# A change to a kernel

A Trainium2 kernel in raw Bass. Each change is traced through the code before it is run; then its result is given, and at the end why.

## The inputs

From the reference program:

~~~python
kernel_name = 'mk_macaron_d1_jaxref_r8_1f7e15'
_drawn_inputs = setup_inputs
def setup_inputs(seed: int=0):
    np.random.seed(seed)
    _w = jnp.asarray
    def _L0_attn_setup():
        import jax, jax.numpy as jnp
        import numpy as np
        from math import log2, floor
        HEADS = 16
        DIM_HEAD = 64
        SCALE = DIM_HEAD ** (-0.5)
        def _get_slopes(heads):
            def pow2_slopes(n):
                start = 2 ** (-2 ** (-(log2(n) - 3)))
                return [start * start ** i for i in range(n)]
            if log2(heads).is_integer():
                return pow2_slopes(heads)
            c = 2 ** floor(log2(heads))
            return pow2_slopes(c) + pow2_slopes(2 * c)[0::2][:heads - c]
        key = jax.random.key(seed)
        k1, k2, k3 = jax.random.split(key, 3)
        b, n, dim = (2, 256, 128)
        inner = HEADS * DIM_HEAD
        x = jax.random.normal(k1, (b, n, dim), dtype=jnp.float32)
        w_qkv = jax.random.normal(k2, (dim, 3 * inner), dtype=jnp.float32) * dim ** (-0.5)
        w_out = jax.random.normal(k3, (inner, dim), dtype=jnp.float32) * inner ** (-0.5)
        b_out = jnp.zeros((dim,), dtype=jnp.float32)
        return {'x': x, 'w_qkv': w_qkv, 'w_out': w_out, 'b_out': b_out}
    _L0_attn_in = _L0_attn_setup()
    def _L0_ffn_setup():
        import jax, jax.numpy as jnp
        import numpy as np
        import math
        BETA = 0.9
        THRESHOLD = 1.0
        NUM_STEPS = 5
        ALPHA = 2.0
        @jax.custom_vjp
        def spike_fn(u):
            return (u > 0).astype(u.dtype)
        def _spike_fwd(u):
            return (spike_fn(u), u)
        def _spike_bwd(u, g):
            s = jnp.pi / 2.0 * ALPHA * u
            return (g * (ALPHA / 2.0) / (1.0 + s * s),)
        spike_fn.defvjp(_spike_fwd, _spike_bwd)
        key = jax.random.key(seed)
        k1, k2, k3 = jax.random.split(key, 3)
        n_embd = 128
        x = jax.random.normal(k1, (4, 256, n_embd), dtype=jnp.float32)
        W_fc = jax.random.normal(k2, (4 * n_embd, n_embd), dtype=jnp.float32) / math.sqrt(n_embd)
        W_proj = jax.random.normal(k3, (n_embd, 4 * n_embd), dtype=jnp.float32) / math.sqrt(4 * n_embd)
        return {'x': x, 'W_fc': W_fc, 'W_proj': W_proj}
    _L0_ffn_in = _L0_ffn_setup()
    _d = {'L0_attn_x': _L0_attn_in['x'], 'L0_attn_w_qkv': _L0_attn_in['w_qkv'], 'L0_attn_w_out': _L0_attn_in['w_out'], 'L0_attn_b_out': _L0_attn_in['b_out'], 'L0_ffn_W_fc': _L0_ffn_in['W_fc'], 'L0_ffn_W_proj': _L0_ffn_in['W_proj']}
    _x0 = _d['L0_attn_x']
    _d['L0_attn_x'] = jax.random.normal(jax.random.fold_in(jax.random.key(seed), 1), (16, 512, 128), dtype=_x0.dtype)
    del _x0
    return _d
def setup_inputs(seed=0):
    import zlib
    import numpy as np
    out = dict(_drawn_inputs(seed))
    spreads = {'L0_attn_b_out': (0.0, 0.1)}
    factors = {}
    for name, (base, spread) in spreads.items():
        noise = np.random.default_rng([zlib.crc32(name.encode()), seed]).standard_normal(out[name].shape)
        drawn = base * np.exp(spread * noise) if base else spread * noise
        out[name] = jnp.asarray(drawn.astype(out[name].dtype))
    for name, factor in factors.items():
        out[name] = (out[name] * factor).astype(out[name].dtype)
    return out
~~~

## The kernel

This version passes the check below. Parts that the changes do not touch are left out, as marked.

~~~python
from contextlib import ExitStack
import concourse.bass as bass
from concourse import mybir
ALU = mybir.AluOpType
ACT = mybir.ActivationFunctionType
F32 = mybir.dt.float32
F32R = mybir.dt.float32r
P = 128
B, N, C = 16, 512, 128
HEADS, DH = 16, 64
F = 4 * C
NT = N // P
FC = F // P
PAIRS = HEADS // 2
INNER = HEADS * DH
SCALE = DH ** -0.5
EPS = 1e-5
BETA, THRESHOLD, STEPS = 0.9, 1.0, 5
SLOPES = [2.0 ** (-0.5 * (h + 1)) for h in range(HEADS)]
MASKED = 3.0e38
TILES = [[(1, 3)], [(1, 2)], [(0, 3)], [(0, 2)], [(1, 1), (0, 1)], [(1, 0), (0, 0)]]
BEATS = len(TILES)
SEG = {hi: n for n, hi in enumerate(x for t in TILES for x in t)}
SEG_TILE = {hi: k for k, t in enumerate(TILES) for hi in t}
WIDTH = [(i + 1) * P for i in range(NT)]
PCOL = [sum(WIDTH[i + 1:]) for i in range(NT)]
# ... lines 27 to 44 left out
SIDE = [
# ... lines 46 to 49 left out
    (2, 4, "y1", 1, 1), (2, 4, "out", 2, -1), (2, 5, "v", 0, 0),
    (3, 0, "q", 0, 0), (3, 1, "out", 3, -1), (3, 2, "k", 0, 0), (3, 4, "v", 1, 0),
    (4, 0, "k", 0, 0), (4, 0, "q", 0, 0), (4, 3, "t3", 0, -1), (4, 4, "v", 0, 0), (4, 4, "fc3", 0, -1),
    (4, 5, "v", 1, 0),
    (5, 0, "q", 0, 0), (5, 1, "k", 0, 0), (5, 3, "fc3", 1, -1), (5, 4, "fc3", 2, -1), (5, 4, "fc3", 3, -1),
    (6, 0, "k", 0, 0), (6, 1, "y3", 0, -1), (6, 1, "y3", 1, -1), (6, 1, "q", 0, 0), (6, 3, "t2", 0, 1),
# ... lines 56 to 61 stand in the diff
LN2 = dict(stats=(5, 4), aggregate=(6, 0), rstd=(6, 1), normalise=(6, 1))
LN3 = dict(stats=(3, 2), aggregate=(3, 3), rstd=(3, 4), normalise=(3, 4))
def macaron_kernel(nc: bass.Bass, x, w_qkv, w_out, b_out, w_fc, w_proj, out):
    ctx = ExitStack()
    with ctx:
        def sb(name, shape, dt=F32):
            return ctx.enter_context(nc.sbuf_tensor(name, shape, dt))
        def sem(name):
            return ctx.enter_context(nc.semaphore(name))
        banks = [ctx.enter_context(nc.psum_tensor(f"bank{i}", [P, 512], F32)) for i in range(8)]
        score_bank, turn_bank, pv_bank, side_bank = banks[0:3], banks[3:5], banks[5], banks[6:8]
# ... lines 73 to 76 left out
        alibi = sb("alibi", [P, HEADS, N])
        wq_hi = sb("wq_hi", [P, INNER], F32R)
        wq_lo = sb("wq_lo", [P, INNER], F32R)
        wk_hi = sb("wk_hi", [P, INNER], F32R)
        wk_lo = sb("wk_lo", [P, INNER], F32R)
        wv_hi = sb("wv_hi", [P, INNER], F32R)
        wv_lo = sb("wv_lo", [P, INNER], F32R)
        wo = sb("wo", [P, PAIRS, C])
        wfc_hi = sb("wfc_hi", [P, F], F32R)
        wfc_lo = sb("wfc_lo", [P, F], F32R)
        wproj = sb("wproj", [P, FC, C])
        bias = sb("bias", [P, C])
        x_in = sb("x_in", [P, 2, NT, C])
        x1b = sb("x1b", [P, 2, NT, C])
        x1 = sb("x1", [P, NT, C])
        x2 = sb("x2", [P, NT, C])
        x3 = sb("x3", [P, NT, C])
        xn = sb("xn", [P, NT, C])
        stats = sb("stats", [P, 3, NT, 6])
# ... lines 96 to 98 left out
        xf_hi = sb("xf_hi", [P, N], F32R)
        xf_lo = sb("xf_lo", [P, N], F32R)
        xa_hi = sb("xa_hi", [P, 2, N], F32R)
        xa_lo = sb("xa_lo", [P, 2, N], F32R)
        hid = sb("hid", [P, FC, N])
# ... lines 104 to 107 left out
        queries = sb("queries", [P, 2, 2, 2, N], F32R)
        q_hi, q_lo = queries[:, :, :, 0, :], queries[:, :, :, 1, :]
        keys = sb("keys", [P, 2, 2, N], F32R)
        k_lo = sb("k_lo", [P, N], F32R)
        vals = sb("vals", [P, 2, NT, 4 * DH])
        negsc = sb("negsc", [P, 3, N])
        negmax = sb("negmax", [P, 2, 8])
        sums = sb("sums", [P, 2, 8])
        rsum = sb("rsum", [P, 2, 8])
# ... lines 117 to 122 stand in the diff
        s_wfc, s_wproj, s_wqkv, s_wo, s_stored = (sem(n) for n in ("s_wfc", "s_wproj", "s_wqkv", "s_wo", "s_stored"))
        s_keys = [[sem(f"s_keys_{n}{h}") for h in range(2)] for n in ("even", "odd")]
        s_twice = [[sem(f"s_twice_{n}{h}") for h in range(2)] for n in ("even", "odd")]
        s_xin = [sem("s_xin_even"), sem("s_xin_odd")]
        s_const, s_const0, s_dist0, s_wT = (sem(n) for n in ("s_const", "s_const0", "s_dist0", "s_wT"))
        s_wfc_hi, s_wfc_lo, s_wproj_out, s_whi, s_wlo, s_alibi = (
            sem(n) for n in ("s_wfc_hi", "s_wfc_lo", "s_wproj_out", "s_whi", "s_wlo", "s_alibi"))
        s_scores, s_biased, s_exp, s_rsum, s_norm = (sem(n) for n in ("s_scores", "s_biased", "s_exp", "s_rsum", "s_norm"))
        s_turned, s_turned_out, s_pv, s_att = (sem(n) for n in ("s_turned", "s_turned_out", "s_pv", "s_att"))
        s_q, s_qhi, s_qlo, s_k, s_khi, s_klo, s_v, s_vals = (
            sem(n) for n in ("s_q", "s_qhi", "s_qlo", "s_k", "s_khi", "s_klo", "s_v", "s_vals"))
        s_fc, s_relu, s_hid, s_y, s_ysb, s_spk = (
            {w: sem(f"{n}{w}") for w in (1, 3)} for n in ("s_fc", "s_relu", "s_hid", "s_y", "s_ysb", "s_spk"))
        s_stats, s_mv, s_ve, s_rstd, s_xn, s_xT, s_xhi, s_xlo = (
# ... lines 137 to 142 stand in the diff
                eng.wait_ge(semaphore, value)
        def tile_no(b, p, k):
            return b * (PAIRS * BEATS) + (p * BEATS + k + 1)
        def turn_no(b, p, t):
# ... lines 147 to 156 stand in the diff
            return (len(TRUNS) * p + t) % TRING
        def score_col(k, n):
            return n * 2 * P
        def v_no(b, q, i):
            return b * PAIRS + (2 * q + i + 1)
        def before(b, p, back):
            return (b, p - back) if p >= back else (b - 1, p - back + PAIRS)
        def exists(b, p):
            return not isinstance(b, int) or (0 <= b < B)
# ... lines 166 to 172 stand in the diff
                return s_xlo[int(kind[1])], b + 1
            if kind in ("fc1", "fc3"):
                return s_relu[int(kind[2])], b * FC + (i + 1)
            if kind in ("y1", "y3"):
                return s_ysb[int(kind[1])], b * 2 + (i + 1)
            return s_x2, b * NT + (i + 1)
# ... lines 179 to 208 left out
        def _(sp):
            xt = x.rearrange("b (t p) c -> b p t c", p=P)
            ot = out.rearrange("b (t p) c -> b p t c", p=P)
            def load_x(b, par):
                wait(sp, s_x1, b - 1)
                sp.dma_start(x_in[:, par, :, :], xt[b] if isinstance(b, int) else
                             xt[bass.ds(b, 1)].rearrange("b p t c -> (b p) t c")).then_inc(s_xin[par], 16)
            def store_x(b):
                wait(sp, s_x3, b + 1)
                sp.dma_start(ot[b] if isinstance(b, int) else
                             ot[bass.ds(b, 1)].rearrange("b p t c -> (b p) t c"), x3[:, :, :]).then_inc(s_stored, 16)
            def place(b, p):
# ... lines 221 to 234 stand in the diff
                    sp.dma_start(queries[low, par, 0, :, :].bitcast(F32),
                                 queries[top, par, 0, :, :].bitcast(F32)).then_inc(s_twice[par][0], 16)
                def top_keys():
                    sp.wait_ge(s_keys[par][1], keys_no(b, p, 1))
                    sp.dma_start(keys[low, par, 0, :].bitcast(F32), k_lo[top, :].bitcast(F32)).then_inc(s_keys[par][0], 16)
                if q_first(p):
                    low_queries()
                    low_keys()
                    top_queries()
                    top_keys()
                else:
                    low_keys()
                    low_queries()
                    top_keys()
                    top_queries()
            def slots(b, par, last):
# ... lines 251 to 255 left out
                if not isinstance(b, int) or b > 0:
                    store_x(b - 1)
            load_x(0, 0)
            sp.dma_start(fc_raw.rearrange("p (t c) -> p t c", c=C), w_fc.rearrange("(t p) c -> p t c", p=P)).then_inc(s_wfc, 16)
            sp.dma_start(proj_raw, w_proj).then_inc(s_wproj, 16)
            sp.dma_start(w_raw, w_qkv).then_inc(s_wqkv, 16)
# ... lines 262 to 285 stand in the diff
                rows = slice(i * P, (i + 1) * P)
                width = max(WIDTH[i], 2 * P)
                for n, (h, _) in enumerate(TILES[k]):
                    dst = score_bank[k % 3][:, score_col(k, n):score_col(k, n) + width]
                    pe.matmul(dst, q_hi[:, p % 2, h, rows], keys[:, p % 2, h, 0:width], start=True, stop=False)
                    mm = pe.matmul(dst, q_lo[:, p % 2, h, rows], keys[:, p % 2, h, 0:width], start=False, stop=True)
# ... lines 292 to 305 left out
            def pv(b, p, j):
                tiles = [place_of(h, j) for h in range(2)]
                pe.wait_ge(s_turned_out, turn_no(b, p, max(t for t, _ in tiles)))
                if j == PVORDER[0]:
                    pe.wait_ge(s_vals, v_no(b, p // 2, 1))
                    wait(pe, s_att, pair_no(b, p - 1))
                for h in range(2):
                    t, col = tiles[h]
                    width = (NT - j) * P
                    mm = pe.matmul(pv_bank[h * DH:(h + 1) * DH, j * P:N],
                                   vals[:, (p // 2) % 2, j, (p % 2) * P + h * DH:(p % 2) * P + (h + 1) * DH],
                                   probT[:, turn_slot(p, t), col:col + width], start=(j == PVORDER[0]),
                                   stop=(j == PVORDER[-1]), skip_group_check=True)
# ... lines 319 to 328 stand in the diff
                    cols = slice(q * 4 * DH, (q + 1) * 4 * DH)
                    mm = product3(dst[:, n * 4 * DH:(n + 1) * 4 * DH], xa_hi[:, par, rows], xa_lo[:, par, rows],
                                  wv_hi[:, cols], wv_lo[:, cols])
                mm.then_inc(s_v, 1)
            def norm_turn(dst, w, b):
                pe.wait_ge(s_xn[w], b + 1)
                for t in range(NT):
                    mm = pe.transpose(dst[:, t * P:(t + 1) * P], xn[:, t, :], ident[:, :])
# ... lines 337 to 345 stand in the diff
                    for t in range(2):
                        rows = slice((2 * half + t) * P, (2 * half + t + 1) * P)
                        mm = pe.matmul(dst[:, t * C:(t + 1) * C], hid[:, i, rows], wproj[:, i, :],
                                       start=(i == 0 and t == 0), stop=(i == FC - 1), skip_group_check=True)
                mm.then_inc(s_y[w], 1)
            def out_tile(dst, t, b, par):
                pe.wait_ge(s_att, pair_no(b, PAIRS - 1))
# ... lines 353 to 362 left out
            def side(n, kind, i, off, b, s, par, last):
                if last:
                    wait(pe, *last)
                dst = side_bank[n % 2][:, :]
                b, par = b + off, (par + off) % 2
                if kind in "qk":
                    qk_tile(dst, kind, b, (s + 1) % PAIRS, par)
                elif kind == "v":
                    v_tile(dst, s // 2, i, par)
                elif kind in ("t1", "t2", "t3"):
                    norm_turn(dst, int(kind[1]), b)
                elif kind in ("fc1", "fc3"):
                    fc_tile(dst, int(kind[2]), i, b)
                elif kind in ("y1", "y3"):
# ... lines 377 to 382 stand in the diff
            def slot(b, s, par, offsets, between=None):
                t_of, pv_of = before(b, s, 1), before(b, s, 2)
                for k in range(BEATS):
                    if exists(b, s):
# ... lines 387 to 400 left out
            def chain(b, names, users=None):
                tiles = [(n, s, kind, i) for n, (s, _, kind, i, off) in enumerate(SIDE) if kind in names]
                users = dict(users or {})
                for n, s, kind, i in tiles:
                    side(n, kind, i, 0, b, s, b % 2, users.get(n % 2))
                    users[n % 2] = freed(kind, i, b, s)
                return users
            def head():
                pe.wait_ge(s_const, 2)
                for ready, raw, bank in ((s_wfc, fc_raw, score_bank[0]), (s_wproj, proj_raw, score_bank[1])):
                    pe.wait_ge(ready, 16)
# ... lines 412 to 430 stand in the diff
                    if k == 0:
                        pe.wait_ge(s_att, pair_no(b, PAIRS - 3))
                        wait(pe, s_biased, tile_no(b, PAIRS - 1, BEATS - 1))
                        for n in range(2):
                            wait(pe, *last_user(len(SIDE) - (len(SIDE) - n) % 2, b, (-1, 0)))
                    if k < NT:
                        last_out(k, range(PAIRS - 2), par)
                slot(B, 0, B % 2, (), early)
                slot(B, 1, B % 2, ())
                pe.wait_ge(s_att, pair_no(b, PAIRS - 1))
# ... lines 441 to 447 stand in the diff
            def bias_wait(b, p, k):
                dve.wait_ge(s_scores, tile_no(b, p, k))
            def bias_max(b, p, k):
                col = 0
                for n, (h, i) in enumerate(TILES[k]):
                    src = score_bank[k % 3][:, score_col(k, n):score_col(k, n) + WIDTH[i]]
                    ins = dve.tensor_tensor_reduce(negsc[:, k % 3, col:col + WIDTH[i]], src,
# ... lines 455 to 457 left out
                ins.then_inc(s_biased, 1)
            def recip(b, p, k):
                dve.wait_ge(s_exp, tile_no(b, p, k))
                cols = slice(SEG[TILES[k][0]], SEG[TILES[k][-1]] + 1)
                dve.reciprocal(rsum[:, p % 2, cols], sums[:, p % 2, cols]).then_inc(s_rsum, 1)
            def stats_of(w, src, b):
                for t in range(NT):
                    ins = dve.bn_stats(stats[:, w - 1, t, :], src[:, t, :])
                ins.then_inc(s_stats[w], 1)
            def aggregate(w, b):
                for t in range(NT):
                    ins = dve.bn_aggr(meanvar[:, w - 1, t, :], stats[:, w - 1, t, :])
                ins.then_inc(s_mv[w], 1)
            def normalise(w, src, b):
# ... lines 472 to 480 left out
                for t in range(NT):
                    ins = dve.tensor_scalar(xn[:, t, :], src[:, t, :], meanvar[:, w - 1, t, 0:1],
                                            rstd[:, w - 1, t:t + 1], ALU.subtract, ALU.mult)
                ins.then_inc(s_xn[w], 1)
            spike_ops = 3 * (STEPS - 1) + 1
            def spike_step(w, b, n, half=None):
                cols, made, base = slice(0, N), s_spk[w], (b - 1 if w == 1 else b) * spike_ops
                if half is not None:
                    cols = slice(half * N // 2, (half + 1) * N // 2)
                    made, base = s_spk_half[half], (0 if w == 1 else spike_ops)
                if n < 2:
                    dve.wait_ge(s_ysb[w], b * 2 + (1 if half == 0 else 2))
                else:
                    dve.wait_ge(made, base + (n if n % 3 != 1 else n - 1))
                mem, sign, fires = (ysb, 1.0, ALU.is_gt) if n < 3 else (negmem, -1.0, ALU.is_lt)
                if n == 0:
                    ins = dve.tensor_scalar(spikes[:, cols], mem[:, cols], THRESHOLD, None, fires)
                elif n % 3 == 0:
                    ins = dve.scalar_tensor_tensor(out=spikes[:, cols], in0=mem[:, cols], scalar=sign * THRESHOLD, in1=spikes[:, cols],
                                                   op0=fires, op1=ALU.add)
                elif n % 3 == 1:
                    ins = dve.scalar_tensor_tensor(out=drive[:, cols], in0=mem[:, cols], scalar=sign * BETA, in1=ysb[:, cols],
                                                   op0=ALU.mult, op1=ALU.add)
                else:
                    ins = dve.scalar_tensor_tensor(out=negmem[:, cols], in0=mem[:, cols], scalar=sign * THRESHOLD, in1=drive[:, cols],
                                                   op0=fires, op1=ALU.subtract)
                ins.then_inc(made, 1)
            def add_spikes(dst, src, w, b, done):
                dve.wait_ge(s_spk[w], (b if w == 1 else b + 1) * spike_ops)
# ... lines 510 to 525 stand in the diff
                dve.wait_ge(s_x1, b + 1)
                stats_of(2, x1, b)
                dve.tensor_tensor(x1b[:, par, :, :], x1[:, :, :],
                                  bias[:, :].rearrange("p (t c) -> p t c", t=1).to_broadcast([P, NT, C]), ALU.add).then_inc(s_x1b, 1)
            def residual2(src, t, b, par):
                dve.wait_ge(s_out, b * NT + (t + 1))
                if t == 0:
                    dve.wait_ge(s_x1b, b + 1)
                dve.tensor_tensor(x2[:, t, :], src[:, 0:C], x1b[:, par, t, :], ALU.add).then_inc(s_x2, 1)
            def stats3(b):
                dve.wait_ge(s_x2, b * NT + NT)
                stats_of(3, x2, b)
            def finish3(b):
                wait(dve, s_stored, b * 16)
                add_spikes(x3[:, :, :], x2[:, :, :], 3, b, s_x3)
            def low_half(n, kind, i, b, s, par):
# ... lines 542 to 552 stand in the diff
                    dve.tensor_tensor(k_lo[:, :], src, keys[:, p % 2, 0, :].bitcast(F32), ALU.subtract).then_inc(s_klo, 1)
                elif kind in ("t1", "t2", "t3"):
                    w = int(kind[1])
                    dve.wait_ge(s_xhi[w], b + 1)
                    hi, lo = (xa_hi[:, par, :], xa_lo[:, par, :]) if w == 2 else (xf_hi[:, :], xf_lo[:, :])
                    dve.tensor_tensor(lo, src, hi.bitcast(F32), ALU.subtract).then_inc(s_xlo[w], 1)
                elif kind == "out":
                    residual2(src, i, b, par)
# ... lines 561 to 608 left out
            def head():
                dve.wait_ge(s_xin[0], 16)
                stats_of(1, x_in[:, 0, :, :], 0)
                dve.wait_ge(s_stats[1], 1)
                aggregate(1, 0)
                dve.wait_ge(s_wfc_hi, 1)
# ... lines 615 to 637 stand in the diff
                    slot(B, s, B % 2, ())
# ... lines 639 to 649 stand in the diff
        @block.scalar
        def _(act):
            def exps(b, p, k):
                act.wait_ge(s_biased, tile_no(b, p, k))
# ... lines 654 to 657 left out
                for h, i in TILES[k]:
                    seg = SEG[h, i]
                    ins = act.activation(prob[:, p % 2, h, PCOL[i]:PCOL[i] + WIDTH[i]], negsc[:, k % 3, col:col + WIDTH[i]],
# ... lines 661 to 663 left out
                ins.then_inc(s_exp, 1)
            def turned_out(b, p, t):
# ... lines 666 to 668 left out
                act.copy(probT[:, turn_slot(p, t), :], turn_bank[(len(TRUNS) * p + t) % 2][:, :]).then_inc(s_turned_out, 1)
            def att_out(b, p, par):
                act.wait_ge(s_pv, pv_no(b, p, NT - 1))
                if p == 2:
                    wait(act, s_out, b * NT)
                act.copy(attT[:, att_at(p, par), :], pv_bank[:, :]).then_inc(s_att, 1)
            def high_half(n, kind, i, b, s, par):
                src = side_bank[n % 2][:, :]
# ... lines 677 to 683 stand in the diff
                    act.wait_ge(s_v, v_no(b, q, i))
                    wait(act, s_pv, pv_no(b, 2 * q - 3, NT - 1))
                    act.copy(vals[:, q % 2, 2 * i:2 * i + 2, :], src.rearrange("p (t n) -> p t n", t=2)).then_inc(s_vals, 1)
                elif kind in ("t1", "t2", "t3"):
                    w = int(kind[1])
                    act.wait_ge(s_xT[w], b + 1)
                    hi = xa_hi[:, par, :] if w == 2 else xf_hi[:, :]
                    if w == 1:
                        wait(act, s_fc[3], (b - 2) * FC)
                    if w == 3:
                        wait(act, s_fc[1], (b + 2) * FC + FC if not isinstance(b, int) else (min(b + 2, B - 1) + 1) * FC)
                    act.copy(hi, src).then_inc(s_xhi[w], 1)
                elif kind in ("fc1", "fc3"):
                    w = int(kind[2])
                    act.wait_ge(s_fc[w], b * FC + (i + 1))
                    if i == 0:
                        if w == 1:
                            wait(act, s_y[3], (b - 2) * 2)
                        else:
                            wait(act, s_y[1], (b + 3 if not isinstance(b, int) else min(b + 3, B)) * 2)
                    act.activation(hid[:, i, :], src, ACT.Relu).then_inc(s_relu[w], 1)
                elif kind in ("y1", "y3"):
                    w = int(kind[1])
                    act.wait_ge(s_y[w], b * 2 + (i + 1))
                    if w == 1:
                        wait(act, s_x3, b - 2)
                    else:
                        wait(act, s_x1, b + 3 if not isinstance(b, int) else min(b + 3, B))
                    act.copy(ysb[:, i * 2 * C:(i + 1) * 2 * C], src[:, 0:2 * C]).then_inc(s_ysb[w], 1)
# ... lines 713 to 726 left out
            def chain(b, names):
                for n, (s, _, kind, i, off) in enumerate(SIDE):
                    if kind in names:
                        high_half(n, kind, i, b, s, b % 2)
            def head():
                act.wait_ge(s_wT, 1)
# ... lines 733 to 746 stand in the diff
                    slot(B, s, B % 2, ())
                chain(B - 1, ("t3", "fc3", "y3"))
            run(act, slot, head, tail)
        @block.gpsimd
        def _(pool):
            def norm(b, p, k):
                pool.wait_ge(s_rsum, tile_no(b, p, k))
                for h, i in TILES[k]:
                    seg = SEG[h, i]
                    pr = prob[:, p % 2, h, PCOL[i]:PCOL[i] + WIDTH[i]]
                    ins = pool.tensor_tensor(pr, pr, rsum[:, p % 2, seg:seg + 1].to_broadcast([P, WIDTH[i]]), ALU.mult)
                ins.then_inc(s_norm, 1)
            def square(w, i, b):
                pool.wait_ge(s_relu[w], b * FC + (i + 1))
                pool.tensor_tensor(hid[:, i, :], hid[:, i, :], hid[:, i, :], ALU.mult).then_inc(s_hid[w], 1)
# ... lines 762 to 777 left out
            def head():
# ... lines 779 to 782 left out
                pool.memset(minus_half[:, :], -0.5).then_inc(s_const, 1)
                pool.wait_ge(s_const0, 1)
                pool.affine_select(out=ident[:, :], in_=ident[:, :], compare_op=ALU.not_equal, fill=1.0, base=0,
                                   pattern=[[-1, P]], channel_multiplier=1).then_inc(s_const, 1)
                pool.wait_ge(s_dist0, 1)
                pool.affine_select(out=dist, in_=dist, compare_op=ALU.is_ge, fill=MASKED, base=N - P,
# ... lines 789 to 803 stand in the diff
def kernel(**inputs):
    import numpy as _np
    import concourse.bacc as _bacc
    from concourse import mybir as _mybir
# ... lines 808 to 821 left out
~~~

## The check

Each version is built for the chip and then run in the instruction-level simulator with its race detector on. The run must end, and the outputs must be finite and agree with the reference within bounds. A version can fail by a data race, a semaphore race, a deadlock, NaN or inf, wrong values, a read of memory that it has not written, or a refusal by the build. The simulator fills memory that was never written with NaN and refuses most reads of bytes that still belong to an earlier tile. The race detector takes semaphore waits and drains, with what follows from them, as order. Queue order serves between TensorE's matmuls and transposes, except in the row-tile case below; on another engine it does not order a compute instruction's write after an earlier compute instruction's read, whatever the distance. It also counts as data races, when nothing orders them, two engines on one PSUM bank and 32-partition quadrant, reads included; two matmuls from different row tiles of one tiling mode into one bank and quadrant; and two Pool instructions in which different Q7 cores both read or both write the same 16 partitions, the cores being counted from each operand's start partition. A wait on an engine's compute instruction covers its earlier compute instructions. Most reads of SBUF or PSUM bytes last written under another tensor's name are refused, padding included.

## Change 1, to the kernel above

~~~diff
--- before.py
+++ after.py
@@ -56,6 +56,7 @@
     (6, 5, "v", 0, 0),
     (7, 0, "v", 1, 0), (7, 1, "q", 0, 1), (7, 2, "k", 0, 1),
 ]
+FIRST = [(1, "q"), (1, "k"), (0, "q"), (0, "k")]
 SPIKE1 = [(2, 5), (2, 5), (3, 0), (3, 1), (3, 4), (3, 4), (4, 4), (4, 4), (4, 4), (4, 4), (5, 0), (5, 3), (5, 4), (5, 4)]
 SPIKE3 = [(6, 3), (6, 3), (6, 3), (6, 5), (6, 5), (7, 0), (7, 1), (7, 1), (7, 2), (7, 3), (7, 3), (7, 5), (7, 5), (7, 5)]
 LN1 = dict(stats=(0, 1), aggregate=(0, 2), rstd=(0, 3), normalise=(0, 3))
@@ -117,6 +118,9 @@
         prob = sb("prob", [P, 2, 2, PHEAD])
         probT = sb("probT", [P, TRING, N])
         attT = sb("attT", [P, PAIRS + 2, N])
+        twice_view = queries[:, 1, :, :, :].rearrange("p h l n -> p (h l n)")
+        def weights_twice(kind, low, h):
+            return (("qk".index(kind) * 2 + low) * 2 + h) * P
         w_raw = prob[:, :, :, :].rearrange("p a h n -> p (a h n)")[:, 0:3 * INNER]
         dist = probT[:, 5, :]
         fc_raw, proj_raw = probT[:, 0, :], probT[:, 1, :]
@@ -137,6 +141,8 @@
             {w: sem(f"{n}{w}") for w in (1, 2, 3)}
             for n in ("s_stats", "s_mv", "s_ve", "s_rstd", "s_xn", "s_xT", "s_xhi", "s_xlo"))
         s_spk_half = [sem("s_spk_first"), sem("s_spk_second")]
+        s_block_half = sem("s_block_half")
+        s_wtwice, s_dup, s_dup_hi, s_first = sem("s_wtwice"), sem("s_dup"), sem("s_dup_hi"), [sem("s_first0"), sem("s_first1")]
         s_out, s_x1, s_x1b, s_x2, s_x3 = (sem(n) for n in ("s_out", "s_x1", "s_x1b", "s_x2", "s_x3"))
         def wait(eng, semaphore, value):
             if not isinstance(value, int) or value > 0:
@@ -147,10 +153,12 @@
             return b * (PAIRS * len(TRUNS)) + (p * len(TRUNS) + t + 1)
         def pair_no(b, p):
             return b * PAIRS + (p + 1)
+        def qk_no(b, p):
+            return b * PAIRS + p
         def twice_no(b, p, h):
-            return (b * (PAIRS // 2) + (p // 2 + 1)) * (16, 32)[h]
+            return (b * (PAIRS // 2) + (p + 1) // 2) * (16, 32)[h]
         def keys_no(b, p, h):
-            return (b * (PAIRS // 2) + (p // 2 + 1)) * (16, 32)[h]
+            return (b * (PAIRS // 2) + (p + 1) // 2) * (16, 32)[h]
         def pv_no(b, p, n):
             return b * (PAIRS * NT) + (p * NT + n + 1)
         def turn_slot(p, t):
@@ -166,7 +174,7 @@
         def freed(kind, i, b, s):
             if kind in "qk":
                 p = (s + 1) % PAIRS
-                return (s_qlo if kind == "q" else s_klo), pair_no(b, p)
+                return ((s_qlo if kind == "q" else s_klo), qk_no(b, p)) if qk_no(b, p) > 0 else (s_first[0], 2)
             if kind == "v":
                 return s_vals, v_no(b, s // 2, i)
             if kind in ("t1", "t2", "t3"):
@@ -221,14 +229,14 @@
                 top, low = slice(0, DH), slice(DH, P)
                 par = p % 2
                 def low_queries():
-                    sp.wait_ge(s_qlo, pair_no(b, p))
+                    sp.wait_ge(s_qlo, qk_no(b, p))
                     for rows in (top, low):
                         sp.dma_start(queries[rows, par, 1, :, :].bitcast(F32),
                                      queries[low, par, 0, :, :].bitcast(F32)).then_inc(s_twice[par][1], 16)
                 def low_keys():
-                    sp.wait_ge(s_khi, pair_no(b, p))
+                    sp.wait_ge(s_khi, qk_no(b, p))
                     sp.dma_start(keys[top, par, 1, :].bitcast(F32), keys[low, par, 0, :].bitcast(F32)).then_inc(s_keys[par][1], 16)
-                    sp.wait_ge(s_klo, pair_no(b, p))
+                    sp.wait_ge(s_klo, qk_no(b, p))
                     sp.dma_start(keys[low, par, 1, :].bitcast(F32), k_lo[low, :].bitcast(F32)).then_inc(s_keys[par][1], 16)
                 def top_queries():
                     sp.wait_ge(s_twice[par][1], twice_no(b, p, 1))
@@ -262,24 +270,30 @@
             sp.dma_start(bias[:, :], b_out.rearrange("(a c) -> a c", a=1).to_broadcast([P, C])).then_inc(s_wo, 16)
             sp.dma_start(wo[:, :, :], w_out.rearrange("(m p) c -> p m c", p=P)).then_inc(s_wo, 16)
             load_x(1, 1)
-            place(0, 0)
             slots(0, 0, 2)
             for b in range(1, B - 3, 2):
                 for ahead in range(2):
                     slots(b + ahead, (1 + ahead) % 2, 2)
             for b in range(B - 3, B):
                 slots(b, b % 2, min(2, B - 1 - b))
-            store_x(B - 1)
-            sp.wait_ge(s_stored, 16 * B)
+            for half in range(2):
+                tiles = slice(half * NT // 2, (half + 1) * NT // 2)
+                sp.wait_ge(*((s_block_half, 2) if half == 0 else (s_x3, B)))
+                sp.dma_start(ot[B - 1][:, tiles, :], x3[:, tiles, :]).then_inc(s_stored, 16)
+            sp.wait_ge(s_stored, 16 * (B + 1))
         @block.tensor
         def _(pe):
-            def product3(dst, w_hi, w_lo, m_hi, m_lo):
+            def product3(dst, w_hi, w_lo, m_hi, m_lo, low_made=None):
                 pe.matmul(dst, w_hi, m_hi, start=True, stop=False)
-                pe.matmul(dst, w_hi, m_lo, start=False, stop=False)
-                return pe.matmul(dst, w_lo, m_hi, start=False, stop=True)
+                pe.matmul(dst, w_lo, m_hi, start=False, stop=False)
+                if low_made:
+                    pe.wait_ge(*low_made)
+                return pe.matmul(dst, w_hi, m_lo, start=False, stop=True)
             def scores(b, p, k, par):
                 first, i = TILES[k][0]
-                if i == NT - 1:
+                if i == NT - 1 and (b, p) == (0, 0):
+                    pe.wait_ge(s_first[first], 2)
+                elif i == NT - 1:
                     pe.wait_ge(s_twice[p % 2][first], twice_no(b, p, first))
                     pe.wait_ge(s_keys[p % 2][first], keys_no(b, p, first))
                 wait(pe, s_biased, tile_no(b, p, k - 3))
@@ -319,10 +333,11 @@
                 mm.then_inc(s_pv, 1)
             def qk_tile(dst, kind, b, p, par):
                 if p == 0:
-                    pe.wait_ge(s_xlo[2], b + 1)
+                    pe.wait_ge(s_xhi[2], b + 1)
                 hi, lo, done = (wq_hi, wq_lo, s_q) if kind == "q" else (wk_hi, wk_lo, s_k)
                 cols = slice(p * P, (p + 1) * P)
-                product3(dst, hi[:, cols], lo[:, cols], xa_hi[:, par, :], xa_lo[:, par, :]).then_inc(done, 1)
+                product3(dst, hi[:, cols], lo[:, cols], xa_hi[:, par, :], xa_lo[:, par, :],
+                         (s_xlo[2], b + 1) if p == 0 else None).then_inc(done, 1)
             def v_tile(dst, q, i, par):
                 for n in range(2):
                     rows = slice((2 * i + n) * P, (2 * i + n + 1) * P)
@@ -337,9 +352,10 @@
                 mm.then_inc(s_xT[w], 1)
             def fc_tile(dst, w, i, b):
                 if i == 0:
-                    pe.wait_ge(s_xlo[w], b + 1)
+                    pe.wait_ge(s_xhi[w], b + 1)
                 rows = slice(i * P, (i + 1) * P)
-                product3(dst, wfc_hi[:, rows], wfc_lo[:, rows], xf_hi[:, :], xf_lo[:, :]).then_inc(s_fc[w], 1)
+                product3(dst, wfc_hi[:, rows], wfc_lo[:, rows], xf_hi[:, :], xf_lo[:, :],
+                         (s_xlo[w], b + 1) if i == 0 else None).then_inc(s_fc[w], 1)
             def y_tile(dst, w, half, b):
                 for i in range(FC):
                     pe.wait_ge(s_hid[w], b * FC + (i + 1))
@@ -377,6 +393,7 @@
                     y_tile(dst, int(kind[1]), i, b)
                 else:
                     out_tile(dst, i, b, par)
+            first_bank = side_bank + turn_bank
             def keep_warm(count):
                 for _ in range(count):
                     pe.matmul(pv_bank[:, 0:P], ident[:, :], ident[:, :], start=True, stop=True)
@@ -412,19 +429,25 @@
                     for m in range(FC):
                         mm = pe.transpose(bank[:, m * P:(m + 1) * P], raw[:, m * P:(m + 1) * P], ident[:, :])
                     mm.then_inc(s_wT, 1)
+                    if bank is score_bank[0]:
+                        keep_warm(6)
+                chain(0, ("t1",))
+                keep_warm(5)
                 pe.wait_ge(s_wfc_lo, 1)
-                users = chain(0, ("t1", "fc1"))
+                users = chain(0, ("fc1",), {n % 2: freed("t1", 0, 0, 0) for n, x in enumerate(SIDE) if x[2] == "t1"})
                 pe.wait_ge(s_wproj_out, 1)
                 users = chain(0, ("y1",), users)
                 pe.wait_ge(s_x1, 1)
                 keep_warm(9)
                 users = chain(0, ("t2",), users)
-                pe.wait_ge(s_wlo, 2)
-                for n in range(len(SIDE) - 2, len(SIDE)):
-                    side(n, SIDE[n][2], 0, 0, 0, PAIRS - 1, 0, users.get(n % 2))
-                pe.wait_ge(s_wlo, 3)
-                pe.wait_ge(s_wo, 32)
-                keep_warm(14)
+                pe.wait_ge(s_xhi[2], 1)
+                for m, (h, kind) in enumerate(FIRST):
+                    if m < 2:
+                        pe.wait_ge(s_wtwice, 2 * m + 2)
+                        pe.wait_ge(*users[m])
+                    product3(first_bank[m][:, :], *[twice_view[:, c:c + P] for c in (weights_twice(kind, low, h) for low in range(2))], xa_hi[:, 0, :], xa_lo[:, 0, :],
+                             (s_xlo[2], 1) if m == 0 else None).then_inc(s_dup, 1)
+                keep_warm(6)
             def tail():
                 b, par = B - 1, (B - 1) % 2
                 def early(k):
@@ -441,7 +464,9 @@
                 for t in range(NT):
                     last_out(t, range(PAIRS - 2, PAIRS), par)
                 keep_warm(16)
-                chain(b, ("t3", "fc3", "y3"), {n: (s_x2, b * NT + NT) for n in range(2)})
+                users = chain(b, ("t3",), {n: (s_x2, b * NT + NT) for n in range(2)})
+                keep_warm(5)
+                chain(b, ("fc3", "y3"), users)
             run(pe, slot, head, tail)
         @block.vector
         def _(dve):
@@ -510,16 +535,19 @@
                 dve.scalar_tensor_tensor(out=dst, in0=spikes[:, :].rearrange("p (t c) -> p t c", c=C), scalar=0.5 / STEPS,
                                          in1=src, op0=ALU.mult, op1=ALU.add).then_inc(done, 1)
             def block_by_halves(dst, src, w, b, done):
-                for n in range(spike_ops):
-                    for half in range(2):
-                        spike_step(w, b, n, half)
+                lead = 5
+                for n in range(spike_ops + lead):
+                    if n < spike_ops:
+                        spike_step(w, b, n, 0)
+                    if n >= lead:
+                        spike_step(w, b, n - lead, 1)
                 for half in range(2):
                     tiles = slice(half * NT // 2, (half + 1) * NT // 2)
                     dve.wait_ge(s_spk_half[half], spike_ops * (1 if w == 1 else 2))
-                    ins = dve.scalar_tensor_tensor(
+                    dve.scalar_tensor_tensor(
                         out=dst[:, tiles, :], in0=spikes[:, half * N // 2:(half + 1) * N // 2].rearrange("p (t c) -> p t c", c=C),
-                        scalar=0.5 / STEPS, in1=src[:, tiles, :], op0=ALU.mult, op1=ALU.add)
-                ins.then_inc(done, 1)
+                        scalar=0.5 / STEPS, in1=src[:, tiles, :], op0=ALU.mult,
+                        op1=ALU.add).then_inc(s_block_half if half == 0 else done, 1)
             def finish1(b, par):
                 add_spikes(x1[:, :, :], x_in[:, par, :, :], 1, b, s_x1)
             def stats2(b, par):
@@ -542,11 +570,11 @@
                 src = side_bank[n % 2][:, :]
                 if kind == "q":
                     p = (s + 1) % PAIRS
-                    dve.wait_ge(s_qhi, pair_no(b, p))
+                    dve.wait_ge(s_qhi, qk_no(b, p))
                     dve.tensor_tensor(q_lo[:, p % 2, 0, :], src, q_hi[:, p % 2, 0, :].bitcast(F32), ALU.subtract).then_inc(s_qlo, 1)
                 elif kind == "k":
                     p = (s + 1) % PAIRS
-                    dve.wait_ge(s_khi, pair_no(b, p))
+                    dve.wait_ge(s_khi, qk_no(b, p))
                     bb, pp = before(b, p, 1)
                     for h in range(2):
                         wait(dve, s_keys[pp % 2][h], keys_no(bb, pp, h))
@@ -615,23 +643,38 @@
                 dve.tensor_tensor(wfc_lo[:, :], score_bank[0][:, :], wfc_hi[:, :].bitcast(F32), ALU.subtract).then_inc(s_wfc_lo, 1)
                 normalise(1, x_in[:, 0, :, :], 0)
                 low_half(number("t1"), "t1", 0, 0, 0, 0)
-                dve.wait_ge(s_const, 3)
-                for h in range(HEADS):
-                    ins = dve.tensor_scalar(alibi[:, h, :], dist, SLOPES[h], None, ALU.mult)
-                ins.then_inc(s_alibi, 1)
-                for m, (hi, lo) in enumerate(((wq_hi, wq_lo), (wk_hi, wk_lo), (wv_hi, wv_lo))):
+                for i in range(FC):
+                    dve.wait_ge(s_relu[1], i + 1)
+                    dve.tensor_tensor(hid[:, i, :], hid[:, i, :], hid[:, i, :], ALU.mult).then_inc(s_hid[1], 1)
+                def weights_low(m, hi, lo):
                     dve.wait_ge(s_whi, m + 1)
                     dve.scalar_tensor_tensor(out=lo[:, :], in0=w_raw[:, m * INNER:(m + 1) * INNER], scalar=-SCALE if m == 0 else 1.0,
                                              in1=hi[:, :].bitcast(F32), op0=ALU.mult, op1=ALU.subtract).then_inc(s_wlo, 1)
+                weights_low(0, wq_hi, wq_lo)
                 block_by_halves(x1[:, :, :], x_in[:, 0, :, :], 1, 0, s_x1)
-                dve.wait_ge(s_wo, 32)
-                stats2(0, 0)
+                dve.wait_ge(s_block_half, 1)
+                for t in range(NT):
+                    if t == NT // 2:
+                        dve.wait_ge(s_x1, 1)
+                    ins = dve.bn_stats(stats[:, 1, t, :], x1[:, t, :])
+                ins.then_inc(s_stats[2], 1)
                 dve.wait_ge(s_stats[2], 1)
                 aggregate(2, 0)
+                weights_low(1, wk_hi, wk_lo)
                 normalise(2, x1, 0)
                 low_half(number("t2"), "t2", 0, 0, 0, 0)
-                for n in range(len(SIDE) - 2, len(SIDE)):
-                    low_half(n, SIDE[n][2], 0, 0, PAIRS - 1, 0)
+                for m, (h, kind) in enumerate(FIRST):
+                    dve.wait_ge(s_dup_hi, m + 1)
+                    bank = (side_bank + turn_bank)[m]
+                    if kind == "q":
+                        ins = dve.tensor_tensor(q_lo[:, 0, h, :], bank[:, :], q_hi[:, 0, h, :].bitcast(F32), ALU.subtract)
+                    else:
+                        ins = dve.tensor_tensor(keys[DH:P, 0, h, :], bank[DH:P, :], keys[DH:P, 0, h, :].bitcast(F32), ALU.subtract)
+                    ins.then_inc(s_first[h], 1)
+                weights_low(2, wv_hi, wv_lo)
+                dve.wait_ge(s_wo, 32)
+                dve.tensor_tensor(x1b[:, 0, :, :], x1[:, :, :],
+                                  bias[:, :].rearrange("p (t c) -> p t c", t=1).to_broadcast([P, NT, C]), ALU.add).then_inc(s_x1b, 1)
                 dve.wait_ge(s_alibi, 1)
             def tail():
                 for s in range(2):
@@ -639,11 +682,18 @@
                 b = B - 1
                 for t in range(NT):
                     residual2(last_out_bank[t], t, b, b % 2)
-                stats3(b)
+                    if t > 0:
+                        dve.wait_ge(s_x2, b * NT + t)
+                        dve.bn_stats(stats[:, 2, t - 1, :], x2[:, t - 1, :])
+                dve.wait_ge(s_x2, b * NT + NT)
+                dve.bn_stats(stats[:, 2, NT - 1, :], x2[:, NT - 1, :]).then_inc(s_stats[3], 1)
                 dve.wait_ge(s_stats[3], b + 1)
                 aggregate(3, b)
                 normalise(3, x2, b)
                 low_half(number("t3"), "t3", 0, b, 0, b % 2)
+                for i in range(FC):
+                    dve.wait_ge(s_relu[3], b * FC + (i + 1))
+                    dve.tensor_tensor(hid[:, i, :], hid[:, i, :], hid[:, i, :], ALU.mult).then_inc(s_hid[3], 1)
                 wait(dve, s_stored, b * 16)
                 block_by_halves(x3[:, :, :], x2[:, :, :], 3, b, s_x3)
             run(dve, slot, head, tail)
@@ -677,7 +727,7 @@
                 if kind in "qk":
                     p = (s + 1) % PAIRS
                     dst, made, done = (q_hi, s_q, s_qhi) if kind == "q" else (keys, s_k, s_khi)
-                    act.wait_ge(made, pair_no(b, p))
+                    act.wait_ge(made, qk_no(b, p))
                     act.copy(dst[:, p % 2, 0, :], src).then_inc(done, 1)
                 elif kind == "v":
                     q = s // 2
@@ -733,14 +783,37 @@
                 act.copy(wfc_hi[:, :], score_bank[0][:, :]).then_inc(s_wfc_hi, 1)
                 act.wait_ge(s_wT, 2)
                 act.copy(wproj[:, :, :].rearrange("p t c -> p (t c)"), score_bank[1][:, :]).then_inc(s_wproj_out, 1)
+                def copy_twice(kind, low, weights):
+                    first = weights_twice(kind, low, 0)
+                    act.copy(twice_view[:, first:first + 4 * DH].rearrange("p (h a n) -> p h a n", h=2, a=2),
+                             weights[:, 0:2 * DH].bitcast(F32).rearrange("p (h a n) -> p h a n", h=2, a=1).to_broadcast([P, 2, 2, DH])
+                             ).then_inc(s_wtwice, 1)
                 chain(0, ("t1", "fc1"))
                 act.wait_ge(s_wqkv, 16)
                 act.mul(wq_hi[:, :], w_raw[:, 0:INNER], -SCALE).then_inc(s_whi, 1)
+                chain(0, ("y1",))
                 act.copy(wk_hi[:, :], w_raw[:, INNER:2 * INNER]).then_inc(s_whi, 1)
                 act.copy(wv_hi[:, :], w_raw[:, 2 * INNER:3 * INNER]).then_inc(s_whi, 1)
-                chain(0, ("y1", "t2"))
-                for n in range(len(SIDE) - 2, len(SIDE)):
-                    high_half(n, SIDE[n][2], 0, 0, PAIRS - 1, 0)
+                act.wait_ge(s_const, 3)
+                act.wait_ge(s_whi, 3)
+                copy_twice("q", 0, wq_hi)
+                for h in range(HEADS):
+                    if h == 2:
+                        act.wait_ge(s_wlo, 1)
+                        copy_twice("q", 1, wq_lo)
+                        copy_twice("k", 0, wk_hi)
+                    ins = act.mul(alibi[:, h, :], dist, SLOPES[h])
+                ins.then_inc(s_alibi, 1)
+                act.wait_ge(s_wlo, 2)
+                copy_twice("k", 1, wk_lo)
+                chain(0, ("t2",))
+                for m, (h, kind) in enumerate(FIRST):
+                    act.wait_ge(s_dup, m + 1)
+                    if kind == "q":
+                        ins = act.copy(q_hi[:, 0, h, :], (side_bank + turn_bank)[m][:, :])
+                    else:
+                        ins = act.copy(keys[:, 0, h, :], (side_bank + turn_bank)[m][:, :])
+                    ins.then_inc(s_dup_hi, 1)
                 act.wait_ge(s_wlo, 3)
             def tail():
                 for s in range(2):
@@ -789,15 +862,11 @@
                                    pattern=[[-1, N]], channel_multiplier=1).then_inc(s_const, 1)
                 pool.wait_ge(s_const, 1)
                 inverse_std(1, 0)
-                for i in range(FC):
-                    square(1, i, 0)
                 inverse_std(2, 0)
             def tail():
                 for s in range(2):
                     slot(B, s, B % 2, ())
                 inverse_std(3, B - 1)
-                for i in range(FC):
-                    square(3, i, B - 1)
             run(pool, slot, head, tail)
 _INS = ['L0_attn_x', 'L0_attn_w_qkv', 'L0_attn_w_out', 'L0_attn_b_out', 'L0_ffn_W_fc', 'L0_ffn_W_proj']
 _OUTS = [((16, 512, 128), 'float32')]
~~~

### Trace

1. Hunks in order.
- `FIRST` lists four head products.
- `twice_view` and `weights_twice` alias `queries[:, 1]`.
- New semaphores are `s_block_half`, `s_wtwice`, `s_dup`, `s_dup_hi` and two `s_first`.
- `qk_no`, `twice_no` and `keys_no` are renumbered, and `freed` gets a `s_first[0]` case.
- SP drops `place(0, 0)` and stores the last block in two halves.
- `product3` is reordered with a mid-group wait; `scores` has a (0,0) case; `qk_tile` and `fc_tile` wait on `s_xhi`.
- The PE head is rebuilt with `first_bank`, and the tail splits its chain around `keep_warm(5)`.
- DVE: `block_by_halves` is skewed by 5, the head is rebuilt, and the tail interleaves statistics and squares.
- ACT head adds `copy_twice`, alibi and the high halves.
- Pool loses its head and tail squares.

2. Counters. Pair (0,0) no longer increments `s_q`, `s_k`, `s_qhi`, `s_khi`, `s_qlo` or `s_klo`. Pair (0,1) gives `qk_no` 1, (0,7) gives 7, (1,0) gives 8, and (15,7) gives 127. Each is the true running count. For `twice_no` in units of 16, even pairs (0,2), (0,4), (0,6), (1,0) give 1, 2, 3, 4, and odd pairs 1, 3, 5, 7 give 1, 2, 3, 4. Both match placements with (0,0) absent. For `k` at p=1, `keys_no(0, 0, h)` is 0 and the wait vanishes. `k_lo` was not used by pair 0, so nothing needs it.

3. `twice_view` layout. The largest start is 7*128, so columns 0..1023 of `queries[:, 1]` are used: h=0, both levels. `copy_twice` fills 256 columns from `first` as (h, a, n), each head's 64 columns twice. The product for head h therefore gives that head's result on partitions 0-63 and again on 64-127. That is what `scores` needs: queries equal on both halves, keys high on top and low below. DVE writes `keys[DH:P, 0, h]` as bank minus high, and `q_lo[:, 0, h]` over all 128. The values agree with the DMA-made layout, and wq already carries `-SCALE`.

4. Do the copies read written weights? ACT waits `s_whi` 3 before q high, `s_wlo` 1 before q low and k high, and `s_wlo` 2 before k low. PE waits `s_wtwice` 2 for m=0 and 4 for m=1; ACT's order is q-hi, q-lo, k-hi, k-lo. The counts fit.

5. When is that scratch overwritten? Pair (0,1) copies into `q_hi[:, 1, 0]` after `s_q` 1, from a PE instruction behind all four products. `q_lo` follows `s_qhi`. The aliasing is ordered.

6. Banks. m=0,1 use the side banks, waiting on `users[m]`; four fc1 tiles fill both parities, the y1 tiles replace both, and t2 then replaces one with `s_xlo[2]`. ACT reads a bank after `s_dup` m+1 and DVE after `s_dup_hi` m+1, so no two engines overlap on a bank. The first turns write those banks after normalisation, which rests on bias, exp and reciprocal instructions behind both engines' reads. The next side jobs get `(s_first[0], 2)`, incremented at m=2 and m=3, covering the earlier DVE reads of both side banks.

7. `scores(0,0)`: TILES[0] is (1,3), and `s_first[1]` reaches 2 after m=0,1. TILES[2] is (0,3), and `s_first[0]` reaches 2 after m=2,3. Both closed.

8. `product3`: the first two matmuls read only `m_hi`; the third, after the `s_xlo` wait, reads `m_lo`. The accumulation flags remain start, middle, stop, and nothing else enters the bank. Later tiles stand behind that wait on PE.

9. Removed PE waits: `s_wlo` 2, `s_wlo` 3 and `s_wo` 32. wq_lo and wk_lo are covered by `s_wtwice` 4, which follows ACT's wait on `s_wlo` 2. wv_hi is covered by ACT's order. wv_lo is written by `weights_low(2)` after all `s_first` increments, so could an early v tile read it too soon? In slot 0, `scores` at k=3 waits for `s_biased` 1, which lies behind `weights_low(2)` on DVE. A v job from the third side job on can also be covered by the `s_qlo` or `s_klo` wait of its bank's former user. Only a v among the very first jobs at beats 0-2 would be exposed. Those SIDE entries are left out; the printed v entries of even slots stand at beats 4 and 5. No printed line shows a race. `wo` is read much later, behind `s_biased` and DVE's `s_wo` wait.

10. Alibi on ACT: `dist` waits `s_const` 3; the largest product is about 2.1e38, finite. DVE waits `s_alibi`, and the later overwrite of probT slot 5 follows DVE's bias. ACT ends its head with `s_wlo` 3, so w_raw in `prob` is read before `exps` overwrites it.

11. Squares on DVE: `s_relu` i+1, in place, then `s_hid`. PE's y tile waits; ACT's next relu follows its own `s_y` wait. Pool's block-1 increments of `s_hid[1]` come after PE has consumed 1..4. In the tail, Pool's block-14 increments were waited for by y3 before fc3 of 15 begins. No wait can be met by another engine's increment.

12. Head deadlock check. DVE squares need relu, then `s_whi` 1, which ACT issues before y1. `block_by_halves` needs `s_ysb[1]`, and ACT's y1 needs only PE and `s_hid`. ACT then waits `s_wlo` 1 (already issued) and `s_wlo` 2, which DVE reaches after aggregate without t2. Then t2, `s_dup`, `s_dup_hi`. The graph is acyclic. Moving PE's t1 before `s_wfc_lo` is harmless, since DVE makes wfc_lo before `normalise`.

13. Skew by 5: from step 2 on each half waits only its own `s_spk_half` count, and each half touches only its columns. For n=4 the wait is 3, covering negmem from step 2; for n=5 it is 5, covering the reads of negmem. Both halves run 13 steps.

14. x1: tiles 0-1 are read after `s_block_half` 1, tiles 2-3 after `s_x1` 1. The x1b addition now comes late; its read of x1 precedes finish1(1), with DVE's bias, ACT's exp and DVE's `s_exp` wait between them. Ordered.

15. Tail: `s_x2` b*NT+t covers tile t-1; the last statistic increments `s_stats[3]` to 16. Stores: `s_block_half` 2 releases half 0 and `s_x3` 16 half 1. DVE's wait is 240 = 15*16; the end wait is 272 = 17 stores. Two DMAs share the semaphore, but the wait is for the full total.

16. `freed` evaluates `qk_no(b, p) > 0`. SP's printed block loop is a Python range; the loop in `run` is left out, so integer b is probable but not printed.

17. Weighing: no fault follows from the printed lines. The riskiest access is the early v read of wv_lo, closed on the printed side by `wait(pe, s_biased, tile_no(b, p, k - 3))` from beat 3 on; next is the scratch in `queries`, closed by `act.wait_ge(made, qk_no(b, p))`. The version is expected to pass.

Verdict before the run: it passes the check (chance of passing: 77 in 100).

### Result

The version passed the check.

## Why change 1 passed

A near version failed with a data race:

~~~text
RaceCondition: Single-core race (core 0)
READ(wq_hi) without proper synchronization with prior op WRITE(wq_hi) which is Activation instruction #8, but this READ is only synchronized with Activation instructions through #7.
Prior Instruction I-21020 : ACT Activation wait:S[s_wqkv]>=16 out=[dt.float32r@wq_hi_set:[[1024, 128], [1, 1024]]] in=[dt.float32@prob_set:[[5120, 128], [1, 1024]], 0, -0.125, 0] func=ActivationFunctionType.Identity  update:S[s_whi]++1
Current Instruction I-21028 : ACT TensorCopy wait:S[s_const]>=3 out=[dt.float32r@queries_set+2048:[[4096, 128], [1, 256]]] in=[dt.float32@wq_hi_set:[[1024, 128], [64, 2], [0, 2], [1, 64]]]  update:S[s_wtwice]++1
~~~

From that version to this one:

~~~diff
--- before.py
+++ after.py
@@ -796,4 +796,5 @@
                 act.copy(wv_hi[:, :], w_raw[:, 2 * INNER:3 * INNER]).then_inc(s_whi, 1)
                 act.wait_ge(s_const, 3)
+                act.wait_ge(s_whi, 3)
                 copy_twice("q", 0, wq_hi)
                 for h in range(HEADS):
~~~

The tightest place is the new read on ACT of weights that ACT itself has just written. `act.mul(wq_hi[:, :], w_raw[:, 0:INNER], -SCALE)` and the `wk_hi` and `wv_hi` copies each add one to `s_whi`. Then `copy_twice("q", 0, wq_hi)` reads `wq_hi` on the same engine. `act.wait_ge(s_whi, 3)` keeps it right, because the count of 3 means all three writes are complete.

The near version lacks only that line. There `act.wait_ge(s_const, 3)` is the wait on I-21028, and the message says this read of `wq_hi` is synchronized only through Activation instruction #7. The write is #8, I-21020, which adds to `s_whi`. The rule comes from the message: queue position on ACT does not order a read after a write. The Trainium skill's VectorE page agrees: it reports stale same-engine reads with no semaphore, a ScalarE accumulator output used as the next `scale` among them. It does not measure this copy.

The same line also covers `copy_twice("k", 0, wk_hi)`. The wait on `s_wlo` 1 implies only `s_whi` 1, so without the line that read would likely be flagged too (not run). The low halves come from DVE and are covered by `s_wlo` 1 and 2.

The trace in hindsight. The forecast was right. Step 4 decided it: "ACT waits `s_whi` 3 before q high" is the line the near version lacks, though the step never says that writer and reader share the engine, and step 17 ranks other accesses as riskier. Step 9 (first `wv_lo` read, SIDE entries for slots 0 and 1) and step 16 (integer `b` in `freed`) rested on left-out lines. Step 14's order for the late `x1b` addition also leaned on unprinted slot code. The pass settles these three for the checker in this version, and nothing about the chip.

To carry over. When a change makes an engine read a buffer that the same engine has just written, find the wait or drain from which that write's completion follows, and for a wait check that its count reaches that write; a wait on an unrelated semaphore such as `s_const` may cover only earlier instructions.
